# A change to a kernel

A Trainium2 kernel in Tile for eight cores. Each change is traced through the code before it is run; then its result is given, and at the end why.

## The inputs

From the reference program:

~~~python
kernel_name = 'mk_seq_preln_d1_jaxref_r8_8ba3ef'
~~~

The reference program's inputs, by name, type and shape, before any split over the cores:

~~~text
L0_attn_x: bfloat16 [4, 1024, 128]
L0_attn_Wq: bfloat16 [128, 128]
L0_attn_bq: bfloat16 [128]
L0_attn_Wk: bfloat16 [128, 128]
L0_attn_bk: bfloat16 [128]
L0_attn_Wv: bfloat16 [128, 128]
L0_attn_bv: bfloat16 [128]
L0_attn_Wo: bfloat16 [128, 128]
L0_attn_bo: bfloat16 [128]
L0_ffn_Wg: bfloat16 [128, 8]
L0_ffn_Ws1: bfloat16 [128, 256]
L0_ffn_Ws3: bfloat16 [128, 256]
L0_ffn_Ws2: bfloat16 [256, 128]
L0_ffn_We1: bfloat16 [8, 128, 256]
L0_ffn_We3: bfloat16 [8, 128, 256]
L0_ffn_We2: bfloat16 [8, 256, 128]
~~~

## The kernel

This version passes the check below.

~~~python
from contextlib import ExitStack
import ml_dtypes
import numpy as np
from concourse import bass, mybir
BF = mybir.dt.bfloat16
FH = mybir.dt.float16
F32 = mybir.dt.float32
ACT = mybir.ActivationFunctionType
ALU = mybir.AluOpType
ENG = mybir.EngineType
EPS = 1e-5
H, NS = 16, 4
SAFE = 39000.0
Y_LAG = 7
LEAD = 3
SCALE = 1.0 / float(np.sqrt(8.0))
def input_shard_spec():
    return {"L0_attn_x": (("core_a", "core_b"), None, None)}
def kernel(tc, ins, outs):
    nc = tc.nc
    out = outs[0]
    x = ins["L0_attn_x"]
    par = nc.gpsimd.partition_id() & 1
    par_pe = {}
    k = np.arange(128)[:, None]
    i = np.arange(64)[None, :]
    masks = np.stack([np.where(k <= 2 * i + p, 1.0, 0.0) for p in range(2)], 0).astype(ml_dtypes.bfloat16)
    mask_d = nc.inline_tensor(masks, name="causal_masks")
    c = np.arange(256)[None, :]
    keeps = np.stack([np.where(c <= 2 * k + p, 1.0, 0.0) for p in range(2)], 0).astype(ml_dtypes.bfloat16)
    keep_d = nc.inline_tensor(keeps, name="causal_keep")
    k_scr = nc.dram_tensor("k_scr", [128, 1024], FH)
    q_scr = nc.dram_tensor("q_scr", [128, NS * 128], FH)
    v_scr = nc.dram_tensor("v_scr", [H, 1024, 8], BF)
    hm = np.zeros((128, H, 128), np.float16)
    for h in range(H):
        hm[8 * h : 8 * h + 8, h, :] = 1.0
    hm_d = nc.inline_tensor(hm, name="head_masks")
    with ExitStack() as st:
        cp = st.enter_context(tc.sbuf_pool(name="const", bufs=1))
        wk = st.enter_context(tc.sbuf_pool(name="work", bufs=2))
        pp = st.enter_context(tc.sbuf_pool(name="probs", bufs=12))
        sm = st.enter_context(tc.sbuf_pool(name="small", bufs=4))
        psA = st.enter_context(tc.psum_pool(name="psA", bufs=1))
        ps_stack = st.enter_context(ExitStack())
        psS = ps_stack.enter_context(tc.psum_pool(name="psS", bufs=3))
        psF = []
        tl = st.enter_context(tc.sbuf_pool(name="tail", bufs=14))
        sl = st.enter_context(tc.sbuf_pool(name="slow", bufs=1))
        x4 = st.enter_context(tc.sbuf_pool(name="x2", bufs=1))
        x_sb = cp.tile([128, 8, 128], BF, name="x_sb")
        xv = x[0].rearrange("(s p) d -> p s d", p=128)
        identt = cp.tile([128, 128], BF, name="ident")
        idht = cp.tile([128, 128], FH, name="idh")
        ident, idh = identt[:], idht[:]
        wraw = cp.tile([128, 4, 128], BF, name="wraw")
        bqk = cp.tile([128, 2], BF, name="bqk")
        hmask = cp.tile([128, H, 128], FH, name="hmask")
        bvo = cp.tile([128, 2, 128], BF, name="bvo")
        cmask = cp.tile([128, 64], BF, name="cmask")
        xq = cp.tile([128, NS, 128], BF, name="xq")
        wg = cp.tile([128, 8], BF, name="wg")
        w1 = cp.tile([128, 9, 256], BF, name="w1")
        w3 = cp.tile([128, 9, 256], BF, name="w3")
        w2 = cp.tile([128, 9, 2, 128], BF, name="w2")
        def attn_in(nm):
            return ins["L0_attn_" + nm]
        def ffn_in(nm):
            return ins["L0_ffn_" + nm]
        nc.sync.dma_start(out=x_sb[:, 0:2, :], in_=xv[:, 0:2, :])
        nc.scalar.dma_start(out=wraw[:, 0, :], in_=attn_in("Wq")[:, :])
        nc.sync.dma_start(out=wraw[:, 1, :], in_=attn_in("Wk")[:, :])
        nc.sync.dma_start(out=bqk[:, 0:1], in_=attn_in("bq")[:, None])
        nc.sync.dma_start(out=bqk[:, 1:2], in_=attn_in("bk")[:, None])
        nc.sync.dma_start(out=x_sb[:, 2:4, :], in_=xv[:, 2:4, :])
        nc.sync.dma_start(out=hmask[:, 0:8, :], in_=hm_d[:, 0:8, :])
        nc.sync.dma_start(out=hmask[:, 8:16, :], in_=hm_d[:, 8:16, :])
        nc.sync.dma_start(out=wraw[:, 2, :], in_=attn_in("Wv")[:, :])
        nc.sync.dma_start(out=bvo[:, 0, :], in_=attn_in("bv")[None, :].to_broadcast([128, 128]))
        nc.sync.dma_start(out=x_sb[:, 4:8, :], in_=xv[:, 4:8, :])
        nc.sync.dma_start(out=wraw[:, 3, :], in_=attn_in("Wo")[:, :])
        nc.sync.dma_start(out=bvo[:, 1, :], in_=attn_in("bo")[None, :].to_broadcast([128, 128]))
        nc.sync.dma_start(out=wg[:], in_=ffn_in("Wg")[:, :])
        nc.sync.dma_start(out=w1[:, 8, :], in_=ffn_in("Ws1")[:, :])
        nc.sync.dma_start(out=w3[:, 8, :], in_=ffn_in("Ws3")[:, :])
        nc.sync.dma_start(out=w2[:, 8], in_=ffn_in("Ws2").rearrange("(c f) d -> f c d", f=128))
        nc.sync.dma_start(out=w1[:, 0:8, :], in_=ffn_in("We1").rearrange("e d f -> d e f"))
        nc.sync.dma_start(out=w3[:, 0:8, :], in_=ffn_in("We3").rearrange("e d f -> d e f"))
        for c in range(2):
            nc.sync.dma_start(out=w2[:, 0:8, c, :], in_=ffn_in("We2").rearrange("e (c f) d -> c f e d", f=128)[c])
        nhalf = cp.tile([128, 8], F32, name="nhalf")
        inv_e = cp.tile([128, 8], F32, name="inv_e")
        qall = cp.tile([128, NS, 128], FH, name="qall")
        ones = cp.tile([128, 128], FH, name="ones")
        same_head = cp.tile([128, 128], FH, name="same_head")
        aslow = cp.tile([128, NS, H, 8], FH, name="aslow")
        flag = cp.tile([128, 1], mybir.dt.int32, name="flag")
        aall = cp.tile([128, NS, H, 8], FH, name="aall")
        vaug = cp.tile([128, 8, H, 9], BF, name="vaug")
        bqkf = cp.tile([128, 2], F32, name="bqkf")
        wT = cp.tile([128, 3, 128], BF, name="wT")
        woT = cp.tile([128, 128], FH, name="woT")
        epst = cp.tile([128, 1], F32, name="epst")
        xn = cp.tile([128, 8, 128], FH, name="xn")
        xT = cp.tile([128, 8, 128], FH, name="xT")
        kT = cp.tile([128, 8, 128], FH, name="kT")
        qm = [cp.tile([128, H, 128], FH, name=f"qm{j}") for j in range(NS)]
        mv = cp.tile([128, 8, 2], F32, name="mv")
        rstd = cp.tile([128, 8], F32, name="rstd")
        xb = cp.tile([128, NS, 128], F32, name="xb")
        osb = [cp.tile([128, 128], BF, name=f"osb{j}") for j in range(NS)]
        every = [cp.tile([128, 8, 128], BF, name=f"every{j}") for j in range(NS)]
        xTq = xT[:].rearrange("p s t -> p (s t)").rearrange("p (j i t) -> p j i t", j=NS, t=2)
        sched = ExitStack()
        sched.enter_context(tc.manual_schedule(engines={ENG.PE, ENG.Activation, ENG.DVE, ENG.Pool}))
        def bn(src, mvt):
            stt = sm.tile([128, 6], F32, name="bnst")
            nc.vector.bn_stats(stt[:], src)
            nc.vector.bn_aggr(mvt, stt[:])
        sts = {}
        def p_stats1(j):
            sts[j] = sm.tile([128, 2, 6], F32, name="bnst2")
            for n in range(2):
                nc.vector.bn_stats(sts[j][:, n, :], x_sb[:, 2 * j + n, :])
        def p_stats2(j):
            for n in range(2):
                nc.vector.bn_aggr(mv[:, 2 * j + n, :], sts[j][:, n, :])
        def p_stats(j):
            p_stats1(j)
            p_stats2(j)
        def p_rstd_pool(j):
            sl = slice(2 * j, 2 * j + 2)
            ve = sm.tile([128, 2], F32, name="ve")
            nc.vector.tensor_scalar_add(ve[:], mv[:, sl, 1], EPS)
            nc.gpsimd.tensor_tensor(rstd[:, sl], ve[:], nhalf[:, 0:2], ALU.pow)
        def p_xn(j, eng):
            for s in (2 * j, 2 * j + 1):
                eng.tensor_scalar(xn[:, s, :], x_sb[:, s, :], mv[:, s, 0:1], rstd[:, s : s + 1], ALU.subtract, ALU.mult)
        def p_slot():
            return psA.tile([128, 512], F32, tag="misc", name="pro")
        def p_xT_mm(j, slot=None):
            pt = (p_slot() if slot is None else slot)[:, 0:128].bitcast(FH).rearrange("p (s t) -> p s t", s=2)
            for s in (2 * j, 2 * j + 1):
                nc.tensor.transpose(pt[:, s - 2 * j, :], xn[:, s, :], idh)
            return pt
        def p_xT_cp(j, pt):
            nc.vector.tensor_copy(xT[:, 2 * j : 2 * j + 2, :], pt)
        def p_qk_mm(j, slot=None):
            pk = (p_slot() if slot is None else slot)
            nc.tensor.matmul(pk[:, 0:128], wT[:, 0, :], xTq[:, j, :, bass.ds(par_pe[0], 1)], start=True, stop=True)
            nc.tensor.matmul(pk[:, 256:512], wT[:, 1, :], xT[:, 2 * j : 2 * j + 2, :], start=True, stop=True)
            return pk
        def p_qk_cp(j, pk):
            nc.vector.tensor_scalar_add(qall[:, j, :], pk[:, 0:128], bqkf[:, 0:1])
        def p_kT(j, pk, eng):
            kp = pk[:, 256:512].rearrange("p (s t) -> p s t", s=2)
            kt = kT[:, 2 * j : 2 * j + 2, :]
            if eng is nc.scalar:
                nc.scalar.activation(kt, kp, ACT.Identity, bias=bqkf[:, 1:2])
            else:
                eng.tensor_scalar_add(kt, kp, bqkf[:, 1:2])
        def p_qm(j, eng, h0, n):
            eng.tensor_tensor(qm[j][:, h0 : h0 + n, :], qall[:, j, :].unsqueeze(1).to_broadcast([128, n, 128]), hmask[:, h0 : h0 + n, :], ALU.mult)
        def p_v_mm(j, slot=None):
            pv_ = (p_slot() if slot is None else slot)[:, 256:512].rearrange("p (s t) -> p s t", s=2)
            for s in (2 * j, 2 * j + 1):
                nc.tensor.matmul(pv_[:, s - 2 * j, :], xT[:, s, :], wT[:, 2, :], start=True, stop=True)
            return pv_
        def p_v_cp(j, pv_):
            for s in (2 * j, 2 * j + 1):
                nc.vector.tensor_tensor(
                    vaug[:, s, :, 0:8],
                    pv_[:, s - 2 * j, :].rearrange("p (h d) -> p h d", h=H),
                    bvo[:, 0, :].rearrange("p (h d) -> p h d", h=H),
                    ALU.add,
                )
        def p_wT_mm(n, slot=None):
            pw = (p_slot() if slot is None else slot)[:, 128:192].bitcast(BF)
            nc.tensor.transpose(pw, wraw[:, n, :], ident)
            return pw
        def p_wT_cp(n, pw):
            nc.vector.tensor_copy(woT[:] if n == 3 else wT[:, n, :], pw)
        units = []
        for j in range(NS):
            order = [2 * j, 2 * j + 1] + list(range(2 * j))
            for kb in order:
                if kb == 2 * j + 1:
                    units.append((j, kb, list(range(16)), 64))
                else:
                    units.append((j, kb, list(range(8)), 0))
                    units.append((j, kb, list(range(8, 16)), 0))
        n_u = len(units)
        s_tiles, p_tiles, pv_t = {}, {}, {}
        last_of = {j: max(u for u in range(n_u) if units[u][0] == j) for j in range(NS)}
        pv_left = {j: sum(len(un[2]) for un in units if un[0] == j) for j in range(NS)}
        pv_first = {j: True for j in range(NS)}
        def e_qk(u):
            j, kb, heads, c0 = units[u]
            n = len(heads)
            s = psS.tile([128, 1024], F32, tag="S", name="S")
            s_tiles[u] = s
            for g in range(2):
                hs = heads[g * n // 2 : (g + 1) * n // 2]
                nc.tensor.matmul(
                    s[:, 512 * g : 512 * (g + 1)], kT[:, kb, :], qm[j][:, hs[0] : hs[-1] + 1, c0:128], start=True, stop=True
                )
        def e_exp(u):
            j, kb, heads, c0 = units[u]
            n, w = len(heads), 128 - c0
            p = pp.tile([128, n, w], BF, tag="P", name="P")
            p_tiles[u] = p
            nc.scalar.activation(p[:], s_tiles.pop(u)[:].rearrange("p (h q) -> p h q", h=n), ACT.Exp, scale=SCALE)
            if kb >= 2 * j:
                for g in range(0, n, 8):
                    ph = p[:, g : g + 8, 0:64]
                    nc.gpsimd.tensor_tensor(ph, ph, cmask[:].unsqueeze(1).to_broadcast([128, 8, 64]), ALU.mult)
        def e_pv(u):
            j, kb, heads, c0 = units[u]
            if j not in pv_t:
                pv_t[j] = psA.tile([128, H, 9], F32, tag="pv", name="pv")
            p = p_tiles.pop(u)
            for a, h in enumerate(heads):
                pv_left[j] -= 1
                nc.tensor.matmul(
                    pv_t[j][c0:128, h, :], p[:, a, :], vaug[:, kb, h, :], start=pv_first[j], stop=pv_left[j] == 0, skip_group_check=True
                )
                pv_first[j] = False
        x1s, x2Ts, ys = {}, {}, {}
        def normalise(j):
            pv = pv_t[j]
            rl = sm.tile([128, H], F32, name="rl")
            return [
                lambda: nc.vector.reciprocal(rl[:], pv[:, :, 8]),
                lambda: nc.vector.tensor_tensor(aall[:, j], pv[:, :, 0:8], rl[:].unsqueeze(2).to_broadcast([128, H, 8]), ALU.mult),
            ]
        gates, wlast, scaled_Ts = {}, [], []
        def e_gate(key):
            gates[key][0] -= 1
            if gates[key][0]:
                return
            _, pg, ex = gates.pop(key)
            nc.scalar.activation(ex[:], pg[:, :, 0:2], ACT.Exp, scale=-1.0)
        def g_slot_post(js, tag, last):
            n, j0 = len(js), js[0]
            def bank(shape, dt, name):
                return psA.tile(shape, dt, tag=tag, name=name)
            def small(shape, name):
                return sm.tile(shape, F32, name=name + str(n))
            yield [lambda: patch(j0, n)]
            pt = bank([128, n, 128], FH, "pat")
            for i in range(n):
                nc.tensor.transpose(pt[:, i, :], aall[:, j0 + i].rearrange("p h d -> p (h d)"), idh)
            yield None
            aT = wk.tile([128, n, 128], FH, name=f"aT{n}")
            yield [lambda: nc.vector.tensor_copy(aT[:], pt[:])]
            po = bank([128, n, 128], F32, "po")
            for i in range(n):
                nc.tensor.matmul(po[:, i, :], aT[:, i, :], woT[:], start=True, stop=True)
            yield None
            x1 = x4.tile([128, n, 128], F32, name=f"x1_{n}")
            mv2 = small([128, n, 2], "mv2")
            stt = small([128, n, 6], "bnst")
            ve = small([128, n], "ve2")
            for i in range(n):
                x1s[j0 + i] = x1[:, i, :]
            yield (
                [lambda: nc.vector.tensor_tensor(x1[:], po[:], xb[:, j0 : j0 + n, :], ALU.add)]
                + [lambda i=i: nc.vector.bn_stats(stt[:, i, :], x1[:, i, :]) for i in range(n)]
                + [lambda i=i: nc.vector.bn_aggr(mv2[:, i, :], stt[:, i, :]) for i in range(n)]
                + [lambda: nc.vector.tensor_scalar_add(ve[:], mv2[:, :, 1], EPS)]
            )
            r2 = small([128, n], "r2")
            nc.gpsimd.tensor_tensor(r2[:], ve[:], nhalf[:, 0:n], ALU.pow)
            yield None
            if not last:
                yield []
                yield None
            if not last:
                yield []
                yield None
            xn2 = wk.tile([128, n, 128], FH, name=f"xn2_{n}")
            yield [
                lambda i=i: nc.vector.tensor_scalar(
                    xn2[:, i, :], x1[:, i, :], mv2[:, i, 0:1], r2[:, i : i + 1], ALU.subtract, ALU.mult
                )
                for i in range(n)
            ]
            pt2 = bank([128, n, 128], FH, "pt2")
            for i in range(n):
                nc.tensor.transpose(pt2[:, i, :], xn2[:, i, :], idh)
            yield None
            x2T = x4.tile([128, n, 9, 128], FH, name=f"x2T{n}")
            for i in range(n):
                x2Ts[j0 + i] = x2T[:, i]
            yield [lambda: nc.vector.tensor_copy(x2T[:, :, 8, :], pt2[:])]
            pg = bank([128, n, 8], F32, "pg")
            for i in range(n):
                nc.tensor.matmul(pg[:, i, :], x2T[:, i, 8, :], wg[:], start=True, stop=True)
            yield None
            ex = small([128, n, 2], "ex")
            m8 = small([128, n, 8], "m8")
            mt = small([128, n, 8], "mt")
            rest = small([128, n, 8], "rest")
            keep = small([128, n, 8], "keep")
            k0 = small([128, n, 8], "k0")
            k1 = small([128, n, 8], "k1")
            den = small([128, n], "den")
            rden = small([128, n], "rden")
            wgt = sm.tile([128, n, 8], F32 if last else FH, name=f"wgt{n}")
            lg = small([128, n, 8], "lg")
            def wide(t, c):
                return t[:, :, c : c + 1].to_broadcast([128, n, 8])
            first = [lambda: nc.vector.tensor_copy(lg[:], pg[:])]
            first += [lambda i=i: nc.vector.max(m8[:, i, :], lg[:, i, :]) for i in range(n)]
            if last:
                first.append(lambda: nc.gpsimd.tensor_tensor(ex[:, 0], inv_e[:, 0:2], m8[:, 0, 0:2], ALU.pow))
            else:
                gates[tag] = [2, m8, ex]
            first += [lambda: nc.vector.memset(mt[:, :, 2:8], 3.0e38), lambda: nc.vector.tensor_copy(mt[:, :, 0:2], m8[:, :, 0:2])]
            first += [lambda i=i: nc.vector.match_replace(rest[:, i, :], mt[:, i, :], lg[:, i, :], -3.0e38) for i in range(n)]
            first += [
                lambda: nc.vector.tensor_tensor(keep[:], lg[:], rest[:], ALU.is_gt),
                lambda: nc.vector.tensor_tensor(k0[:], lg[:], wide(m8, 0), ALU.is_equal),
                lambda: nc.vector.tensor_tensor(k0[:], k0[:], keep[:], ALU.mult),
                lambda: nc.vector.tensor_tensor(k1[:], keep[:], k0[:], ALU.subtract),
            ]
            if last:
                for i in range(0, len(first), 2):
                    yield first[i : i + 2]
                    yield None
            else:
                yield first
                yield None
            if not last:
                yield []
                yield None
            ops = [
                lambda: nc.vector.tensor_scalar(ex[:], ex[:], 1.0e37, 1.0, ALU.min, ALU.add),
                lambda: nc.vector.tensor_tensor(den[:], ex[:, :, 0], ex[:, :, 1], ALU.add),
                *([lambda: nc.vector.tensor_scalar_mul(den[:], den[:], 3.0)] if last else []),
                lambda: nc.vector.tensor_tensor(k0[:], k0[:], wide(ex, 1), ALU.mult),
                lambda: nc.vector.tensor_tensor(k1[:], k1[:], wide(ex, 0), ALU.mult),
                lambda: nc.vector.reciprocal(rden[:], den[:]),
                lambda: nc.vector.tensor_tensor(k0[:], k0[:], k1[:], ALU.add),
                lambda: nc.vector.tensor_tensor(wgt[:], k0[:], rden[:].unsqueeze(2).to_broadcast([128, n, 8]), ALU.mult),
            ]
            if last:
                wlast.append(wgt)
                for i in range(0, len(ops), 2):
                    yield ops[i : i + 2]
                    yield None
                return
            xs = [x4.tile([128, 8, 128], FH, name=f"xs{i}") for i in range(n)]
            def scaled(i, c, eng):
                es = slice(4 * c, 4 * c + 4)
                eng.tensor_tensor(
                    xs[i][:, es, :],
                    xn2[:, i, :].unsqueeze(1).to_broadcast([128, 4, 128]),
                    wgt[:, i, es].unsqueeze(2).to_broadcast([128, 4, 128]),
                    ALU.mult,
                )
            def half(i, c, pt3):
                nc.vector.tensor_copy(x2T[:, i, 4 * c : 4 * c + 4, :], pt3[:, 4 * c : 4 * c + 4, :])
            def scaled_T(i):
                if i < 2:
                    pt3 = bank([128, 8, 128], FH, "pt3")
                else:
                    pt3 = psF[0].tile([128, 8, 128], FH, tag="J", bufs=5, name="pt3")
                for e in range(8):
                    nc.tensor.transpose(pt3[:, e, :], xs[i][:, e, :], idh)
                return [lambda c=c: half(i, c, pt3) for c in range(2)]
            yield ops
            yield None
            yield [lambda c=c: scaled(0, c, nc.vector) for c in range(2)] + [
                lambda i=i, c=c: scaled(i, c, nc.gpsimd) for i in range(1, n) for c in range(2)
            ]
            scaled_Ts.extend(lambda i=i: scaled_T(i) for i in range(n))
            yield None
        def mm_h(o, j, e):
            for f in range(2):
                nc.tensor.matmul(o[:, f, :], w1[:, e, 128 * f : 128 * f + 128], x2Ts[j][:, 8, :], start=True, stop=True)
        def mm_g(o, j, e):
            for f in range(2):
                nc.tensor.matmul(o[:, f, :], w3[:, e, 128 * f : 128 * f + 128], x2Ts[j][:, 8 if j == NS - 1 else e, :], start=True, stop=True)
        jobs = [(j, 8) for j in range(NS - 2)] + [(j, e) for j in range(NS - 2) for e in range(8)]
        order = [8] + list(range(8))
        mix = [NS - 1] * LEAD + [NS - 2, NS - 1] * (9 - LEAD) + [NS - 2] * LEAD
        left = {NS - 2: list(order), NS - 1: list(order)}
        jobs += [(j, left[j].pop(0)) for j in mix]
        j_tiles, j_silu, j_prod = {}, {}, {}
        def f_hg(k):
            s = psF[0].tile([128, 2, 2, 128], F32, tag="J", bufs=5, name="hg")
            j_tiles[k] = s
            mm_h(s[:, 0], *jobs[k])
            mm_g(s[:, 1], *jobs[k])
        def f_silu(k):
            a = tl.tile([128, 2, 128], BF, tag="tsilu", name="tsilu")
            j_silu[k] = a
            nc.scalar.activation(a[:], j_tiles[k][:, 0], ACT.Silu)
        def f_prod(k):
            b = tl.tile([128, 2, 128], BF, tag="tprod", name="tprod")
            j_prod[k] = b
            if k in on_pool:
                gs = tl.tile([128, 2, 128], BF, tag="tgate", name="tgate")
                nc.scalar.copy(gs[:], j_tiles.pop(k)[:, 1])
                nc.gpsimd.tensor_tensor(b[:], gs[:], j_silu.pop(k)[:], ALU.mult)
            else:
                nc.vector.tensor_tensor(b[:], j_tiles.pop(k)[:, 1], j_silu.pop(k)[:], ALU.mult)
        def y_at(j, e):
            if j < NS - 1 or e == 8:
                if "all" not in y_t:
                    y_t["all"] = psA.tile([128, NS, 128], F32, tag="misc", name="yall")
                return "all", y_t["all"][:, j, :]
            c = e % 2
            if c not in y_t:
                if c:
                    y_t[c] = psF[0].tile([128, 4, 128], F32, tag="Y", bufs=1, name="ylast1")
                else:
                    y_t[c] = psA.tile([128, 4, 128], F32, tag="pv", name="ylast0")
            return e, y_t[c][:, e // 2, :]
        def f_y(k):
            j, e = jobs[k]
            b = j_prod.pop(k)
            key, dst = y_at(j, e)
            first = final = True
            if key == "all":
                y_left[0] -= 1
                first, final = key not in y_open, not y_left[0]
                y_open.add(key)
            for f in range(2):
                nc.tensor.matmul(dst, b[:, f, :], w2[:, e, f, :], start=first and f == 0, stop=final and f == 1, skip_group_check=True)
        acc = {}
        def f_out(k):
            j, e = jobs[k]
            if j == NS - 1:
                src = y_at(j, e)[1]
                sc = 1.0 / 3.0 if e == 8 else wlast[0][:, 0, e : e + 1]
                lane = e % 2
                dst = tl.tile([128, 128], F32, tag="acc", name="acc")
                if e == 1:
                    nc.vector.tensor_scalar(dst[:], src, sc, None, ALU.mult)
                else:
                    prev = x1s[j] if e == 8 else acc[lane][:]
                    nc.vector.scalar_tensor_tensor(dst[:], src, sc, prev, ALU.mult, ALU.add)
                acc[lane] = dst
                if e == 7:
                    nc.vector.tensor_tensor(osb[j][:], acc[0][:], acc[1][:], ALU.add)
                    send(j)
            elif e == 7:
                nc.vector.scalar_tensor_tensor(osb[j][:], y_t["all"][:, j, :], 1.0 / 3.0, x1s[j], ALU.mult, ALU.add)
                send(j)
        y_t, y_open = {}, set()
        y_left = [sum(j < NS - 1 or e == 8 for j, e in jobs)]
        on_pool = {k for k in range(len(jobs) - 4) if k % 2}
        def stage(name, queue):
            r = pe_phase(name, queue)
            if state[name] == "dve" and queue:
                r = pe_phase(name, queue)
            return r
        def phase2():
            while posts:
                for op in stage("posts", posts):
                    op()
                for key in list(gates):
                    e_gate(key)
            for dl, v in sorted(pend_pv):
                if v == n_u - 1:
                    ps_stack.close()
                    psF.append(st.enter_context(tc.psum_pool(name="psF", bufs=1, reuse_waits="tile")))
                    ops = scaled_Ts[0]()
                    f_hg(0)
                    for op in ops:
                        op()
                e_pv(v)
            tail = [g_slot_post([NS - 1], "pv", True)]
            state["tail"] = "dve"
            n_j = len(jobs)
            for op in normalise(NS - 1):
                op()
            done_y = done_out = 0
            k = 0
            while done_out < n_j:
                outs_ready = done_y
                for _ in range(2):
                    if done_y < n_j and (done_y <= k - Y_LAG or k >= n_j):
                        f_y(done_y)
                        done_y += 1
                if 1 <= k < n_j:
                    f_hg(k)
                chain, chain3 = [], []
                if k % 2 == 0:
                    chain3 = stage("tail", tail)
                if k in (2, 12):
                    chain = scaled_Ts[1 if k == 2 else 2]()
                if k < n_j:
                    f_silu(k)
                while done_out < outs_ready:
                    f_out(done_out)
                    done_out += 1
                for op in chain3:
                    op()
                if k < n_j:
                    f_prod(k)
                for op in chain:
                    op()
                k += 1
        ov = out.rearrange("b (j p t) d -> j p b t d", j=NS, t=2)
        def send(j):
            inc = cc.remote_dma_broadcast_einops(every[j][:], osb[j][:], remote_sem=cc.sems[j], repeat="R p f -> S p R f")
            cc.wait_inc(cc.sems[j], inc, acquire=[every[j][:]])
            nc.sync.dma_start(out=ov[j], in_=every[j][:].rearrange("p (b t) d -> p b t d", t=2))
        cc = st.enter_context(tc.collective(replica_groups=[list(range(8))], shared_outs=[e[:] for e in every], sems=NS))
        warm = cp.tile([128, 512], FH, name="warm")
        par_pe[0] = nc.tensor.partition_id() & 1
        nc.vector.memset(warm[:], 0.0)
        nc.vector.memset(epst[:], EPS)
        nc.gpsimd.memset(ident, 1.0)
        nc.gpsimd.affine_select(ident, ident, pattern=[[-1, 128]], compare_op=ALU.is_equal, fill=0.0, base=0, channel_multiplier=1)
        nc.gpsimd.tensor_copy(idh, ident)
        nc.gpsimd.memset(nhalf[:], -0.5)
        nc.gpsimd.memset(inv_e[:], float(np.exp(-1.0)))
        nc.gpsimd.dma_start(out=cmask[:], in_=mask_d[bass.ds(par, 1), :, :].rearrange("o k i -> (o k) i"))
        nc.gpsimd.tensor_copy(bqkf[:], bqk[:])
        wps = psA.tile([128, 512], F32, tag="pv", name="wps")
        def warm_up(n, w=512):
            for _ in range(n):
                nc.tensor.matmul(wps[:, 0:w], warm[:, 0:128], warm[:, 0:w], start=True, stop=True)
        warm_up(4)
        p_stats(0)
        sd = sm.tile([128, 2], F32, name="sd")
        nc.scalar.activation(sd[:], mv[:, 0:2, 1], ACT.Sqrt, bias=epst[:])
        nc.vector.reciprocal(rstd[:, 0:2], sd[:])
        pw = psS.tile([128, 2, 128], BF, tag="S", name="pwqk")
        for n in range(2):
            nc.tensor.transpose(pw[:, n, :], wraw[:, n, :], ident)
        warm_up(7, 128)
        nc.scalar.copy(wT[:, 0:2, :], pw[:])
        nc.scalar.preload_act_table(ACT.Exp)
        p_xn(0, nc.vector)
        p_stats1(1)
        pt = p_xT_mm(0)
        warm_up(4, 128)
        p_xT_cp(0, pt)
        p_stats2(1)
        p_rstd_pool(1)
        nc.gpsimd.memset(vaug[:, :, :, 8:9], 1.0)
        nc.gpsimd.memset(ones[:], 1.0)
        nc.gpsimd.tensor_copy(same_head[:].rearrange("p (h d) -> p h d", d=8), hmask[:, :, 0:8])
        nc.gpsimd.dma_start(
            out=xq[:], in_=x[0].rearrange("(j p t) d -> p j t d", p=128, t=2)[:, :, bass.ds(par, 1), :].rearrange("p j t d -> p j (t d)")
        )
        pk = p_qk_mm(0)
        warm_up(4)
        p_qk_cp(0, pk)
        p_kT(0, pk, nc.scalar)
        p_qm(0, nc.vector, 0, 4)
        p_qm(0, nc.vector, 4, 4)
        e_qk(0)
        p_xn(1, nc.vector)
        pt = p_xT_mm(1)
        p_qm(0, nc.vector, 8, 8)
        e_qk(1)
        p_xT_cp(1, pt)
        pk1 = p_qk_mm(1)
        p_stats(2)
        p_rstd_pool(2)
        p_qk_cp(1, pk1)
        p_qm(1, nc.vector, 0, 4)
        p_qm(1, nc.vector, 4, 4)
        def slow_attention():
            gp, ve = nc.gpsimd, nc.vector
            bad = nc.values_load(flag[0:1, 0:1], engines=[ENG.Pool, ENG.DVE, ENG.SP], min_val=0, max_val=1)
            with tc.If(bad > 0):
                keep = sl.tile([128, 256], BF, name="skeep")
                gp.dma_start(out=keep[:], in_=keep_d[bass.ds(par, 1), :, :].rearrange("o k i -> (o k) i"))
                neg = sl.tile([128, 256], F32, name="sneg")
                ve.tensor_scalar(neg[:], keep[:], 9.0e15, -9.0e15, ALU.mult, ALU.add)
                nc.sync.dma_start(out=k_scr[:, :], in_=kT[:].rearrange("p s t -> p (s t)"))
                nc.sync.dma_start(out=q_scr[:, :], in_=qall[:].rearrange("p j i -> p (j i)"))
                for s in range(8):
                    nc.sync.dma_start(out=v_scr[:, 128 * s : 128 * s + 128, :].rearrange("h k d -> k h d"), in_=vaug[:, s, :, 0:8])
                for j in range(NS):
                    n = 256 * (j + 1)
                    qt = sl.tile([128, 128], FH, name="sqt")
                    nc.sync.dma_start(out=qt[:], in_=q_scr[:, 128 * j : 128 * j + 128].rearrange("d i -> i d"))
                    for h0 in range(0, H, 4):
                        sc = sl.tile([128, 4, 1024], F32, name="ssc")
                        m = sl.tile([128, 4], F32, name="sm")
                        l = sl.tile([128, 4], F32, name="sl")
                        oc = sl.tile([128, NS, 32], F32, name="soc")
                        o = sl.tile([128, 32], F32, name="so")
                        for c in range(j + 1):
                            ks = slice(256 * c, 256 * c + 256)
                            big = sl.tile([128, 32, 256], F32, name="sbig")
                            for d0 in (0, 16):
                                kb = sl.tile([128, 16, 256], FH, tag="skv", name="skb")
                                r0 = 8 * h0 + d0
                                nc.sync.dma_start(out=kb[:], in_=k_scr[r0 : r0 + 16, ks].unsqueeze(0).to_broadcast([128, 16, 256]))
                                qh = qt[:, r0 : r0 + 16].unsqueeze(2).to_broadcast([128, 16, 256])
                                gp.tensor_tensor(big[:, d0 : d0 + 16, :], kb[:], qh, ALU.mult)
                            ve.tensor_reduce(
                                sc[:, :, ks], big[:].rearrange("p (h d) k -> p h k d", d=8), mybir.AxisListType.X, ALU.add
                            )
                        gp.tensor_scalar_mul(sc[:, :, 0:n], sc[:, :, 0:n], SCALE)
                        dg = sc[:, :, n - 256 : n]
                        gp.tensor_tensor(dg, dg, keep[:].unsqueeze(1).to_broadcast([128, 4, 256]), ALU.mult)
                        gp.tensor_tensor(dg, dg, neg[:].unsqueeze(1).to_broadcast([128, 4, 256]), ALU.add)
                        ve.tensor_reduce(m[:], sc[:, :, 0:n], mybir.AxisListType.X, ALU.max)
                        mb = m[:].unsqueeze(2).to_broadcast([128, 4, n])
                        gp.tensor_tensor(sc[:, :, 0:n], mb, sc[:, :, 0:n], ALU.subtract)
                        gp.tensor_tensor(sc[:, :, 0:n], inv_e[:, 0:1].unsqueeze(2).to_broadcast([128, 4, n]), sc[:, :, 0:n], ALU.pow)
                        ve.tensor_reduce(l[:], sc[:, :, 0:n], mybir.AxisListType.X, ALU.add)
                        ve.reciprocal(l[:], l[:])
                        for c in range(j + 1):
                            ks = slice(256 * c, 256 * c + 256)
                            big = sl.tile([128, 32, 256], F32, name="sbig")
                            for i in range(4):
                                vb = sl.tile([128, 256, 8], BF, tag="skv", name="svb")
                                nc.sync.dma_start(out=vb[:], in_=v_scr[h0 + i, ks, :].unsqueeze(0).to_broadcast([128, 256, 8]))
                                gp.tensor_tensor(
                                    big[:, 8 * i : 8 * i + 8, :],
                                    vb[:].rearrange("p k d -> p d k"),
                                    sc[:, i, ks].unsqueeze(1).to_broadcast([128, 8, 256]),
                                    ALU.mult,
                                )
                            ve.tensor_reduce(oc[:, c, :], big[:], mybir.AxisListType.X, ALU.add)
                        ve.tensor_reduce(o[:], oc[:, 0 : j + 1, :].rearrange("p c x -> p x c"), mybir.AxisListType.X, ALU.add)
                        ve.tensor_tensor(
                            aslow[:, j, h0 : h0 + 4, :],
                            o[:].rearrange("p (h d) -> p h d", d=8),
                            l[:].unsqueeze(2).to_broadcast([128, 4, 8]),
                            ALU.mult,
                        )
        def patch(j0, n):
            nc.vector.copy_predicated(
                aall[:, j0 : j0 + n].rearrange("p j h d -> p (j h d)"),
                flag[:].to_broadcast([128, 128 * n]),
                aslow[:, j0 : j0 + n].rearrange("p j h d -> p (j h d)"),
            )
        def g_prologue():
            yield []
            yield None
            yield [lambda: p_qm(1, nc.vector, 8, 8), lambda: p_xn(2, nc.vector)]
            slot = p_slot()
            pt2 = p_xT_mm(2, slot)
            pw = p_wT_mm(2, slot)
            yield None
            yield [lambda: p_xT_cp(2, pt2), lambda: p_wT_cp(2, pw), lambda: p_stats1(3)]
            pk2 = p_qk_mm(2)
            yield None
            yield [lambda: p_qk_cp(2, pk2), lambda: p_kT(2, pk2, nc.vector), lambda: p_stats2(3), lambda: p_rstd_pool(3)]
            pvp0 = p_v_mm(0)
            yield None
            yield [lambda: p_v_cp(0, pvp0), lambda: p_qm(2, nc.vector, 0, 4)]
            pvp1 = p_v_mm(1)
            yield None
            yield [lambda: p_v_cp(1, pvp1), lambda: p_qm(2, nc.vector, 4, 4)]
            pw = p_wT_mm(3)
            yield None
            yield [lambda: p_wT_cp(3, pw), lambda: p_qm(2, nc.vector, 8, 8)]
            pvp2 = p_v_mm(2)
            yield None
            yield [lambda: p_v_cp(2, pvp2), lambda: p_xn(3, nc.vector)]
            yield None
            yield []
            pt3 = p_xT_mm(3)
            yield None
            yield [lambda: p_xT_cp(3, pt3)]
            pk3 = p_qk_mm(3)
            yield None
            yield [lambda: p_qk_cp(3, pk3), lambda: p_kT(3, pk3, nc.vector)]
            pvp3 = p_v_mm(3)
            yield None
            sqk = cp.tile([128, 8, 128], FH, name="sqk")
            sqq = cp.tile([128, NS, 128], FH, name="sqq")
            nmx = cp.tile([128, 3], F32, name="nmx")
            okt = cp.tile([128, 1], FH, name="okt")
            def square(dst, src):
                return lambda: nc.vector.tensor_tensor(dst, src, src, ALU.mult)
            def norms(rhs):
                nm = p_slot()
                nc.tensor.matmul(nm[:], same_head[:], rhs, start=True, stop=True)
                return nm
            def peak(i, nm):
                return lambda: nc.vector.tensor_reduce(nmx[:, i : i + 1], nm[:], mybir.AxisListType.X, ALU.max)
            yield [lambda: p_v_cp(3, pvp3), lambda: p_qm(3, nc.vector, 0, 4)]
            yield None
            yield [lambda: p_qm(3, nc.vector, 4, 4)]
            yield None
            nc.gpsimd.tensor_tensor(xb[:], xq[:], bvo[:, 1, :].unsqueeze(1).to_broadcast([128, NS, 128]), ALU.add)
            nc.gpsimd.memset(aslow[:], 0.0)
            yield [lambda: p_qm(3, nc.vector, 8, 8)]
            yield None
            yield [square(sqk[:, 0:4, :], kT[:, 0:4, :]), square(sqk[:, 4:8, :], kT[:, 4:8, :])]
            nm = norms(sqk[:, 0:4, :])
            yield None
            yield [peak(0, nm), square(sqq[:], qall[:])]
            yield None
            yield []
            nm = norms(sqk[:, 4:8, :])
            yield None
            yield [peak(1, nm)]
            yield None
            yield []
            nm = norms(sqq[:])
            yield None
            yield [
                peak(2, nm),
                lambda: nc.vector.tensor_tensor(nmx[:, 0:1], nmx[:, 0:1], nmx[:, 1:2], ALU.max),
                lambda: nc.vector.tensor_tensor(nmx[:, 0:1], nmx[:, 0:1], nmx[:, 2:3], ALU.mult),
                lambda: nc.vector.tensor_scalar(okt[:], nmx[:, 0:1], SAFE, None, ALU.is_le),
            ]
            yield None
            yield []
            cnt = p_slot()
            nc.tensor.matmul(cnt[:, 0:1], ones[:], okt[:], start=True, stop=True)
            yield None
            yield [lambda: nc.vector.tensor_scalar(flag[:], cnt[:, 0:1], 127.5, None, ALU.is_lt)]
            yield None
        def resume(queue):
            while queue:
                r = next(queue[0], "end")
                if r != "end":
                    return r
                queue.pop(0)
            return None
        def weave(streams):
            streams = [list(x) for x in streams if x]
            while streams:
                for x in streams:
                    x.pop(0)()
                streams = [x for x in streams if x]
        pros, posts = [g_prologue()], []
        pend_pv, fin = [], []
        state = {"pros": "dve", "posts": "dve"}
        def pe_phase(name, queue):
            if state[name] == "pe" and queue:
                resume(queue)
                state[name] = "dve"
                return []
            if queue:
                r = resume(queue)
                if queue:
                    state[name] = "pe"
                return r or []
            return []
        for u in range(n_u):
            e_exp(u)
            if u == 1:
                p_kT(1, pk1, nc.scalar)
            if u == max(v for v in range(n_u) if units[v][1] == 2 * NS - 1) + 1:
                slow_attention()
            for key in list(gates):
                e_gate(key)
            if u + 2 < n_u:
                e_qk(u + 2)
            streams = [normalise(j) for j in fin]
            if NS - 2 in fin:
                posts.append(g_slot_post(list(range(NS - 1)), "misc", False))
            fin = []
            post_ops = pe_phase("posts", posts)
            if state["posts"] == "dve" and posts:
                post_ops = pe_phase("posts", posts)
            pro_ops = pe_phase("pros", pros)
            if state["pros"] == "dve" and pros:
                pro_ops = pe_phase("pros", pros)
            weave([[f for x in streams for f in x]])
            weave([pro_ops])
            weave([post_ops])
            c0 = units[u][3]
            diag = units[u][1] >= 2 * units[u][0]
            pend_pv.append((u + (5 if u < 3 else 6 + (c0 > 0) if diag else 3 if u < n_u - 6 else 2), u))
            for dl, v in sorted(pend_pv):
                if dl <= u:
                    e_pv(v)
                    pend_pv.remove((dl, v))
                    if pv_left[units[v][0]] == 0 and units[v][0] < NS - 1:
                        fin.append(units[v][0])
        nc.scalar.preload_act_table_set("silu_and_others")
        phase2()
        sched.close()
~~~

## The check

Each version is built for the chip and then run in the instruction-level simulator with its race detector on. The run must end, and the outputs must be finite and agree with the reference within bounds. A version can fail by a data race, a semaphore race, a deadlock, NaN or inf, wrong values, a read of memory that it has not written, or a refusal by the build. The simulator fills memory that was never written with NaN and refuses most reads of bytes that still belong to an earlier tile. Tile gives a tile its slot at its first write; tiles of one tag take their slots in the order in which the code first writes them, while other ready work may be reordered; a deadlock over slots is found when the kernel is built.

## Change 1, to the kernel above

~~~diff
--- before.py
+++ after.py
@@ -13,6 +13,8 @@
 SAFE = 39000.0
 Y_LAG = 7
 LEAD = 3
+WARM = 2
+P_LAG = 1
 SCALE = 1.0 / float(np.sqrt(8.0))
 def input_shard_spec():
     return {"L0_attn_x": (("core_a", "core_b"), None, None)}
@@ -362,7 +364,7 @@
             def half(i, c, pt3):
                 nc.vector.tensor_copy(x2T[:, i, 4 * c : 4 * c + 4, :], pt3[:, 4 * c : 4 * c + 4, :])
             def scaled_T(i):
-                if i < 2:
+                if i < 1:
                     pt3 = bank([128, 8, 128], FH, "pt3")
                 else:
                     pt3 = psF[0].tile([128, 8, 128], FH, tag="J", bufs=5, name="pt3")
@@ -371,8 +373,16 @@
                 return [lambda c=c: half(i, c, pt3) for c in range(2)]
             yield ops
             yield None
-            yield [lambda c=c: scaled(0, c, nc.vector) for c in range(2)] + [
-                lambda i=i, c=c: scaled(i, c, nc.gpsimd) for i in range(1, n) for c in range(2)
+            yield [
+                lambda i=i, c=c, g=g: scaled(i, c, g)
+                for i, c, g in [
+                    (0, 0, nc.vector),
+                    (0, 1, nc.gpsimd),
+                    (1, 0, nc.vector),
+                    (1, 1, nc.gpsimd),
+                    (2, 0, nc.gpsimd),
+                    (2, 1, nc.gpsimd),
+                ]
             ]
             scaled_Ts.extend(lambda i=i: scaled_T(i) for i in range(n))
             yield None
@@ -382,12 +392,18 @@
         def mm_g(o, j, e):
             for f in range(2):
                 nc.tensor.matmul(o[:, f, :], w3[:, e, 128 * f : 128 * f + 128], x2Ts[j][:, 8 if j == NS - 1 else e, :], start=True, stop=True)
-        jobs = [(j, 8) for j in range(NS - 2)] + [(j, e) for j in range(NS - 2) for e in range(8)]
+        jobs = [(j, 8) for j in range(NS - 1)] + [(j, e) for j in range(NS - 2) for e in range(8)]
         order = [8] + list(range(8))
-        mix = [NS - 1] * LEAD + [NS - 2, NS - 1] * (9 - LEAD) + [NS - 2] * LEAD
-        left = {NS - 2: list(order), NS - 1: list(order)}
+        mix = [NS - 1] * LEAD + [NS - 2, NS - 1] * (9 - LEAD) + [NS - 2] * (LEAD - 1)
+        left = {NS - 2: list(range(8)), NS - 1: list(order)}
         jobs += [(j, left[j].pop(0)) for j in mix]
         j_tiles, j_silu, j_prod = {}, {}, {}
+        def f_hg2():
+            s = psS.tile([128, 2, 2, 2, 128], F32, tag="S", name="hgw")
+            for k in range(2):
+                j_tiles[k] = s[:, k]
+                mm_h(s[:, k, 0], *jobs[k])
+                mm_g(s[:, k, 1], *jobs[k])
         def f_hg(k):
             s = psF[0].tile([128, 2, 2, 128], F32, tag="J", bufs=5, name="hg")
             j_tiles[k] = s
@@ -451,7 +467,7 @@
                 send(j)
         y_t, y_open = {}, set()
         y_left = [sum(j < NS - 1 or e == 8 for j, e in jobs)]
-        on_pool = {k for k in range(len(jobs) - 4) if k % 2}
+        on_pool = {k for k in range(len(jobs) - 4) if k % 2 and k >= 7}
         def stage(name, queue):
             r = pe_phase(name, queue)
             if state[name] == "dve" and queue:
@@ -467,10 +483,13 @@
                 if v == n_u - 1:
                     ps_stack.close()
                     psF.append(st.enter_context(tc.psum_pool(name="psF", bufs=1, reuse_waits="tile")))
+                    dummy = psF[0].tile([128, 512], F32, tag="J", bufs=5, name="dummy")
+                    for _ in range(WARM):
+                        nc.tensor.matmul(dummy[:], warm[:, 0:128], warm[:], start=True, stop=True)
                     ops = scaled_Ts[0]()
-                    f_hg(0)
                     for op in ops:
                         op()
+                    f_hg(2)
                 e_pv(v)
             tail = [g_slot_post([NS - 1], "pv", True)]
             state["tail"] = "dve"
@@ -482,16 +501,16 @@
             while done_out < n_j:
                 outs_ready = done_y
                 for _ in range(2):
-                    if done_y < n_j and (done_y <= k - Y_LAG or k >= n_j):
+                    if done_y < n_j and (done_y <= k - Y_LAG or k >= n_j + P_LAG):
                         f_y(done_y)
                         done_y += 1
-                if 1 <= k < n_j:
+                if 3 <= k < n_j:
                     f_hg(k)
                 chain, chain3 = [], []
                 if k % 2 == 0:
                     chain3 = stage("tail", tail)
-                if k in (2, 12):
-                    chain = scaled_Ts[1 if k == 2 else 2]()
+                if k in (0, 8):
+                    chain = scaled_Ts[1 if k == 0 else 2]()
                 if k < n_j:
                     f_silu(k)
                 while done_out < outs_ready:
@@ -499,10 +518,10 @@
                     done_out += 1
                 for op in chain3:
                     op()
-                if k < n_j:
-                    f_prod(k)
                 for op in chain:
                     op()
+                if 0 <= k - P_LAG < n_j:
+                    f_prod(k - P_LAG)
                 k += 1
         ov = out.rearrange("b (j p t) d -> j p b t d", j=NS, t=2)
         def send(j):
@@ -754,6 +773,8 @@
                 e_gate(key)
             if u + 2 < n_u:
                 e_qk(u + 2)
+            if u == n_u - 2:
+                f_hg2()
             streams = [normalise(j) for j in fin]
             if NS - 2 in fin:
                 posts.append(g_slot_post(list(range(NS - 1)), "misc", False))
~~~

### Trace

1. The hunks, in order.
- Constants `WARM = 2` and `P_LAG = 1`.
- `scaled_T`: only i=0 uses the `misc` bank; i=1 moves to psF tag `J`.
- `scaled`: the six half products are redivided between DVE and Pool, writing `xs[i]`.
- `jobs`: (2,8) moves to index 2, and `mix` and `left` change.
- `f_hg2`: a new psS tile, tag `S`, for jobs 0 and 1.
- `on_pool` starts at 7.
- `phase2`: a `dummy` J tile, then `scaled_Ts[0]`, then `f_hg(2)`.
- The loop: `f_hg` from 3, chains at k=0 and 8, `f_prod` one trip later, final Y work from `n_j + P_LAG`.
- Main loop: `f_hg2()` at `u == n_u - 2`.

2. Unit counts. j=0 gives 3 units, j=1 gives 7, j=2 gives 11, j=3 gives 15, so `n_u` is 36. Units of j=2 are 10..20. PV 20 has deadline 23, so the post generator enters at u=24. `f_hg2` comes at u=34.

3. Are `x2Ts[0]` and `x2Ts[1]` set by u=34? `pe_phase` advances one PE part and one DVE part per trip. u=24 patch, 25 aT, 26 x1, 27 and 28 empty, 29 xn2, 30 the x2T copy, 31 the gate, 32 empty, 33 ops, 34 scaled, 35 the extend of `scaled_Ts`. The index-8 slice is written at u=30, and the shared weights come from DMA tiles. Job 0 is (0,8) and job 1 is (1,8), so both operands exist.

4. Job counts. 3 + 16 + 17 = 36, as before. `mix` holds j=3 at 3+6=9 places and j=2 at 6+2=8, equal to the `left` lists of 9 and 8. Job 3 is (0,0), after `scaled_Ts[0]`. Job 11 is (1,0), after the k=0 chain. Job 22 is (2,0), after the k=8 chain. `x2Ts[3]` is set by the tail at k=8, and job 19 is its first user. No index is missing.

5. Product lag. At k, `f_prod(k-1)` comes after `f_silu(k)`, so `j_silu` has the key. `f_y` asks at most for k-7. At k=36 it asks for at most 29; `f_prod(35)` runs at k=36, and the drain starts at k=37. The tail begins its selection at k=10; the weight ops run k=20..26, and `f_out(20)` comes at k=28. Closed.

6. The scaled products. xs[0] and xs[1] each have a DVE half and a Pool half, and xs[2] is all Pool. All six are SBUF operands, legal on Pool. The transposes read both halves and Tile orders the engines by tile. Closed.

7. Shape of `hgw`: 2*2*2*128*4 = 4096 bytes, two banks, the size of an S tile. Job 0 is exactly the first 2048 bytes and job 1 the second, so no matmul output crosses a bank. psA 2 banks plus psS 3*2 = 8 banks. psF has J 5 plus Y 1 = 6. Space is level.

8. Slot of `hgw`. With rotation, `pwqk` is number 0, S(u) is u+1, and `hgw` is 37, hence slot 1, the slot of S(33), whose Exp was issued at u=33. Taking that slot is safe. S(35) is in slot 0 and S(34) in slot 2.

9. Lifetime of `hgw`: does anything read it after `ps_stack.close()`? The close comes in `phase2` before PV 35. The readers are `f_silu(0)` at k=0, `f_silu(1)` at k=1, `f_prod(0)` at k=1 and `f_prod(1)` at k=2. All four follow the close. In the kernel before the change, every S reader was issued by u=35. So psF is opened over banks whose tile still has readers ahead in the code.

10. Which J tile meets those banks? With psF laid out J0..J4 then Y over the six banks, `hgw` in slot 1 holds banks 2 and 3, that is J2 and J3. J order: `dummy` J0, `f_hg(2)` J1, `pt3` of i=1 J2, `f_hg(3)` J3. J0 and J1 wait only for Exp 35, because `reuse_waits="tile"` works tile by tile. J2 must wait for the release of `hgw`, and a release depends on all accessors.

11. The queue orders at k=0, under `manual_schedule` of PE, Activation, DVE and Pool. PE: eight transposes into J2. DVE: the patch op, then `half(1, 0)` and `half(1, 1)`, which read J2. At k=1 DVE has `f_prod(0)` and at k=2 `f_prod(1)`; neither is in `on_pool`, since that now starts at 7. The transposes wait for `f_prod(1)`, which stands behind `half(1, 0)` on DVE, which waits for the transposes. This is a cycle.

12. Does another slot choice escape? If the first free slot is taken each time, S0 may take slot 0 again after `pwqk`, and `hgw` falls on slot 0, banks 0 and 1. Then `dummy` waits for `hgw`. PV 35 and the later PE work stand behind it, and the DVE copies of `scaled_Ts[0]` stand before `f_prod(0)`: a cycle again. On slot 2 the banks are J4 and Y, J4 is first written at k=4, after `f_prod(1)` at k=2, and no cycle arises. The printed lines do not fix the allocator's choice, but two of three places close the cycle, the plain rotation among them.

13. Could the release be cut at the close instead? Then J2 would be written while `f_silu(0)` and `f_prod(0)` still have to read it, a read of another tile's bytes. The lines do not show that; a release that counts all accessors gives the wait.

14. Remaining places. `dummy` is one bank, written by PE from `warm`, zeroed by memset, and never read. Later J tiles: hg6 needs hg2 free (`f_prod(2)` at k=3), hg7 needs `pt3` copied, and `pt3` of i=2 at k=8 needs hg4 (k=5). The Trainium skill's PSUM page says `first_mm` clears the whole bank's bits; the J tiles do not accumulate across matmuls, so this does no harm.

15. Weighing. Job indices, lags, shapes and the early inputs close. What stays open is `hgw` outliving psS: its DVE readers stand behind copies that need the bank it holds. The forecast is a slot cycle found at the build, with a pass possible only if the slots fall clear of the early J tiles.

Verdict before the run: it deadlocks (chance of passing: 35 in 100).

### Result

The version deadlocked.

~~~text
concourse.bass_interp.DeadlockException: Deadlock detected!
Core 0, ins I-2137, BassTilePoolBoundary (release boundary of pool psS) from kernel.py::484 deadlocked waiting for instruction I-2196, InstTensorTensor from kernel.py::424 to complete in instruction I-2137
Core 0, ins I-2137, BassTilePoolBoundary (release boundary of pool psS) from kernel.py::484 deadlocked waiting for instruction I-2188, InstTensorTensor from kernel.py::424 to complete in instruction I-2137
Core 0, ins I-2137, BassTilePoolBoundary (release boundary of pool psS) from kernel.py::484 deadlocked waiting for instruction I-3287, BassTileRelease from test.py::544 to start in instruction I-2137
Core 0, ins I-2138, BassTilePoolBoundary (alloc boundary of pool psF) from kernel.py::485 deadlocked waiting for instruction I-2137, BassTilePoolBoundary (release boundary of pool psS) from kernel.py::484 to start in instruction I-2138
Core 0, ins I-2142, InstMatmult from kernel.py::488 deadlocked waiting for instruction I-2138, BassTilePoolBoundary (alloc boundary of pool psF) from kernel.py::485 to complete in instruction I-2142
Core 0, ins I-2143, InstMatmult from kernel.py::488 deadlocked waiting for instruction I-2138, BassTilePoolBoundary (alloc boundary of pool psF) from kernel.py::485 to complete in instruction I-2143
Core 0, ins I-2143, InstMatmult from kernel.py::488 deadlocked waiting for instruction I-2142, InstMatmult from kernel.py::488 to start in instruction I-2143
Core 0, ins I-2145, InstMatmult from kernel.py::372 deadlocked waiting for instruction I-2143, InstMatmult from kernel.py::488 to start in instruction I-2145
Core 0, ins I-2146, InstMatmult from kernel.py::372 deadlocked waiting for instru
~~~

## Trying a fix

Step 9 found it: I-2188 and I-2196 (line 424) are likely `f_prod(0)` and `f_prod(1)`. The psS boundary I-2137 waits for them, holding I-2138 and thus the `dummy` matmuls I-2142 and I-2143. The message is cut after I-2146. All `hgw` readers must precede the close.

~~~diff
--- before.py
+++ after.py
@@ -482,4 +482,8 @@
             for dl, v in sorted(pend_pv):
                 if v == n_u - 1:
+                    for w in range(2):
+                        f_silu(w)
+                    for w in range(2):
+                        f_prod(w)
                     ps_stack.close()
                     psF.append(st.enter_context(tc.psum_pool(name="psF", bufs=1, reuse_waits="tile")))
@@ -512,5 +516,5 @@
                 if k in (0, 8):
                     chain = scaled_Ts[1 if k == 0 else 2]()
-                if k < n_j:
+                if 2 <= k < n_j:
                     f_silu(k)
                 while done_out < outs_ready:
@@ -521,5 +525,5 @@
                 for op in chain:
                     op()
-                if 0 <= k - P_LAG < n_j:
+                if 2 <= k - P_LAG < n_j:
                     f_prod(k - P_LAG)
                 k += 1
~~~

Both activations and both products now stand before the close and before every DVE copy that needs psF, and they need only the `f_hg2` matmuls from `u == n_u - 2`, so the boundary can be passed. `f_y(0)` still comes at k=7, with 14 buffers for `tprod`. Six PSUM banks still pass from psS to psF, and the five J slots turn over without a wait on later work. The remaining risk is a second fault behind the deadlock, in the moved chains or lagged products. Chance of passing: 85 in 100.

The patched version passed the check.

The pass shows that the deadlock is gone and hid no second fault; the patched version was not run on a chip. The patch cures the fault and keeps `f_hg2`; the activations and products of jobs 0 and 1 leave the loop, so the `P_LAG` trip no longer applies to those two products. "All `hgw` readers must precede the close" is too strong: by the order of the code, placing them ahead of the `scaled_Ts[0]` copies, after the close, would also break the ring; this was not run. The J-slot count was not tested alone.

## Why change 1 failed

A pool's release boundary waits for every access to its tiles, also for accesses written after the close, and the next pool in those banks waits for that boundary as a whole. The message shows this rule. Before the change the last psS readers were the `e_exp` activations, all issued before `phase2()`. The part of the ring through `half(0, 0)` and `half(0, 1)` comes from the order of the code; the printed lines of the message do not reach it.

On a chip. The build stops while the instructions are being ordered, so no program exists and nothing reaches a chip.

The trace in hindsight. Step 9 decided it, and the pass after its readers were moved bears it out. The mechanism was then placed too narrowly. Step 10 is false in "J0 and J1 wait only for Exp 35": `reuse_waits="tile"` did not lift the wait at this boundary, so `dummy` waits too. Step 11 holds, but the ring already closes through `half(0, 0)`, ahead of `half(1, 0)` on DVE. Step 12 is false where on slot 2 "no cycle arises" and in "two of three places close the cycle", since all three do, and so is step 15's "a pass possible only if the slots fall clear of the early J tiles": the boundary waits for the products whatever the slot. The result settles step 13's doubt: the close did not cut the release short.

To carry over. When a tile is added to a pool that is closed mid-kernel, list every access to it that is written after the close; if an in-order engine queues one of them behind work that waits, directly or through another queue, for the next pool in the same banks, the pool boundary closes a cycle whichever slot the tile has.
